# A change to a kernel

A Trainium2 kernel in raw Bass. Each change is traced through the code before it is run; then its result is given, and at the end why.

## The kernel

This version passes the check below. Parts that the changes do not touch are left out, as marked.

~~~python
from contextlib import ExitStack
import concourse.bass as bass
from concourse import mybir
P = 128
F32 = mybir.dt.float32
BF16 = mybir.dt.bfloat16
ALU = mybir.AluOpType
ACT = mybir.ActivationFunctionType
AX = mybir.AxisListType
RMAX = bass.bass_isa.ReduceOp.max
EPS = 1e-5
QP = 127.0
MIN_RANGE = 1e-6
MAGIC = 12582912.0
def gated_xattn_ffn(nc, x, ctx, ctxT, gates, cols, bp, b2, wk, bk_blocks, wk_blocks, bq_rows, w1T, w2T, out):
    B, N, D = x.shape
    HID = w1T.shape[1]
    NH = D // P
    NT = N // P
    KH = HID // P
    T = B * NT
    SCALE = float(D) ** -0.5
    PIECES = 8
    PW = NH * HID // PIECES
    SLOTS = 3
    CH = 4
    CW = KH // CH * N
    SPILLED = B - SLOTS
    MAXIMA = B * CH - 2 + 2 * KH // CH
    HEAD = P + 1
# ... lines 31 to 36 left out
    spill = nc.dram_tensor("spilled_hidden", (SPILLED * CH, P, CW), F32, kind="Internal").ap()
    with ExitStack() as es:
        def sb(name, shape, dt):
            return es.enter_context(nc.sbuf_tensor(name, shape, dt))
        def sem(name):
            return es.enter_context(nc.semaphore(name))
        X = sb("X", [P, B, NT, D], F32)
# ... lines 44 to 46 left out
        mid = sb("mid", [P, 3072], F32)
# ... lines 48 to 66 left out
        Z = sb("Z", [P, 2 * NH], F32)
# ... lines 68 to 82 left out
        def cut(n):
            place[0] += n
            assert place[0] <= 2 * CH * CW
            return flat[:, place[0] - n:place[0]]
# ... lines 87 to 95 left out
        ones = cut(P)
# ... lines 97 to 100 left out
        W2o = w2f[:, 1024:2048].rearrange("p (j e) -> p j e", e=P)
        bvb = w2f[:, 2048:3072].rearrange("p (j e) -> p j e", e=P)
        c_sb = w2f[:, 3072:3584]
        M_sb = [M0, w2f[:, 3584:4096].rearrange("p (h e) -> p h e", h=NH)]
        wk_rows = w2f[:, 0:1024].rearrange("p (j e) -> p j e", e=P)
        Rh = mid[:, 0:512]
        wkm = mid[:, 1024:1536]
        ksum = mid[:, 2048:2560].rearrange("p (h e) -> p h e", h=NH)
        bpt = mid[:, 2560:3072]
        xqT = mid[:, :].bitcast(BF16).rearrange("p (s k n) -> p s k n", s=SLOTS, k=NH)
        b2t = mid[:, 0:512]
        hq = w1q[:, :].rearrange("p (c k n) -> p c k n", c=CH, n=N)
        WQ, BQ, WV, BV = \
            [[colv[:, (4 * g + c) * NH:(4 * g + c + 1) * NH] for g in range(2)] for c in range(4)]
        WP = colv[:, 8 * NH:9 * NH]
        B1 = colv[:, 9 * NH:9 * NH + KH]
        PS = es.enter_context(nc.psum_tensor("PS", [P, 8, 512], F32))
        psG = PS[:, 0:2, 0:2 * HEAD].rearrange("p a (h e) -> p a h e", h=2)
        psR = PS[:, 0:2, :].rearrange("p a (h e) -> p (a h) e", e=P)
# ... lines 120 to 122 left out
        psC = PS[:, 4, :]
        def out_bank(b, i):
            return (5, 6, 7, b - (B - 2) if isinstance(b, int) and b >= B - 2 else 2)[i]
        H_BANK = [0, 1, 2, 3, 6, 7]
        def hidden_bank(s, h):
            return H_BANK[(KH * s + h) % len(H_BANK)]
        assert KH * SLOTS % len(H_BANK) == 0
        psX = PS[:, 4:6, :].bitcast(BF16).rearrange("p a (k n) -> p (a k) n", n=N)
        cols_in, gates_in, wk_in, bp_in, blocks_in, b2_in = (sem(n) for n in
            ("cols_in", "gates_in", "wk_in", "bp_in", "blocks_in", "b2_in"))
        x_in = [sem(f"x_in{s}") for s in range(2)]
        k_in = [sem(f"k_in{s}") for s in range(2)]
        cT_in = [sem(f"cT_in{s}") for s in range(2)]
        first_in = sem("first_in")
        row_done = sem("row_done")
        w1_in = [sem(f"w1_in{k}") for k in range(NH)]
        w2_in = [sem(f"w2_in{n}") for n in range(2)]
        zeroed = sem("zeroed")
        ident_ready = sem("ident_ready")
        consts = sem("consts")
        tanh_ready = sem("tanh_ready")
        setup = sem("setup")
        bn_done, ln_step, ln1_done, pow_done, nmr_done = (sem(n) for n in
            ("bn_done", "ln_step", "ln1_done", "pow_done", "nmr_done"))
        q_done, ks_step, g_done, sk_done, rh_done = (sem(n) for n in
            ("q_done", "ks_step", "g_done", "sk_done", "rh_done"))
        a_step, aT_done, L_done, r_done = (sem(n) for n in ("a_step", "aT_done", "L_done", "r_done"))
        gw_done, s_done, nb_done, exp_done = (sem(n) for n in ("gw_done", "s_done", "nb_done", "exp_done"))
        rz_done, rw_done, dg_done, t_done, tn_done, tl_done = (sem(n) for n in
            ("rz_done", "rw_done", "dg_done", "t_done", "tn_done", "tl_done"))
        m_done, c_done, csb_done, xc_done = (sem(n) for n in ("m_done", "c_done", "csb_done", "xc_done"))
        o_done, x2_done, nm_done, sq_done, mxd_done = (sem(n) for n in
            ("o_done", "x2_done", "nm_done", "sq_done", "mxd_done"))
        fence_done, ve_done, rstd_done = (sem(n) for n in ("fence_done", "ve_done", "rstd_done"))
        w1_step, w1y_done, w1q_done = (sem(n) for n in ("w1_step", "w1y_done", "w1q_done"))
        w1_all, w2_all, x_all, h_all = (sem(n) for n in ("w1_all", "w2_all", "x_all", "h_all"))
        w2_step, w2y_done, w2q_done = (sem(n) for n in ("w2_step", "w2y_done", "w2q_done"))
        xs_step, xs_pow, scales = (sem(n) for n in ("xs_step", "xs_pow", "scales"))
        y_done, xq_done, xT_done, xqT_done = (sem(n) for n in ("y_done", "xq_done", "xT_done", "xqT_done"))
        h_done, gelu_done, hm_done = (sem(n) for n in ("h_done", "gelu_done", "hm_done"))
# ... lines 163 to 169 left out
        def loads(b, s):
            return (b - s) * 8 + 16
        def squared(b):
            return q_sb.rearrange("p i h d -> p i (h d)") if isinstance(b, int) and b == B - 1 else sq_sb
        def on(b):
            return not isinstance(b, int) or 0 <= b < B
        def wait(eng, semaphore, n):
            if not isinstance(n, int) or n > 0:
                eng.wait_ge(semaphore, n)
        def steps(eng, body):
            for b in range(-2, 2):
                body(b, b % 2)
            with eng.Fori(0, (B - 4) // 2) as j:
                for s in range(2):
                    body(2 * j + 2 + s, s)
            for b in range(B - 2, B + 2):
                body(b, b % 2)
        def groups(eng, body):
            with eng.Fori(0, B // SLOTS) as j:
                for s in range(SLOTS):
                    body(SLOTS * j + s, s, j, False)
            for g in range(B // SLOTS * SLOTS, B):
                body(g, g % SLOTS, g // SLOTS, g == B - 1)
        def positions(eng, body):
            with eng.Fori(0, 2) as j:
                for k in range(SLOTS):
                    body(SLOTS * j + k, j * -SPILLED + (SPILLED + k), (SPILLED + k) % SLOTS, j,
                         j if k % 2 == 0 else j * -1 + 1)
            for p in range(2 * SLOTS, B):
                body(p, (p + SPILLED) % B, (p + SPILLED) % SLOTS, p // SLOTS, p % 2)
        def out_parts(p, i):
            return [(0, D // 2), (D // 2, D // 2)] if isinstance(p, int) and (p, i) == (B - 1, NT - 1) else [(0, D)]
        block = es.enter_context(nc.Block())
        @block.sync
        def _(sp):
            def load_x(b, s):
                wait(sp, bn_done, 4 * (b - 1))
                sp.dma_start(X[:, b, :, :], x_v[b]).then_inc(x_in[s], 16)
            def load_k(b, s):
                wait(sp, ks_step, 3 * (b - 1))
                wait(sp, g_done, b - 1)
                sp.dma_start(k_sb[s][:, :, :, 0:P],
                             ctx_v[b].rearrange("p i (h e) -> p i h e", h=NH)).then_inc(k_in[s], 16)
            def load_cT(b, s):
                wait(sp, o_done, 4 * (b - 1))
                sp.dma_start(cT_sb[s], ctxT[b]).then_inc(cT_in[s], 16)
            def load_w2(q):
                sp.wait_ge(w1q_done, q + 1)
                sp.dma_start(w_stage[:, bass.ds(q * PW, PW)].rearrange("p (k n) -> p k n", n=D),
                             w2_v[q]).then_inc(w2_in[2 * q // PIECES], 16)
# ... lines 220 to 232 left out
            def load_w1(k):
                sp.dma_start(w_stage.rearrange("p (k a n) -> p k a n", k=NH, n=PW)[:, k], w1_v[:, k]).then_inc(w1_in[k], 16)
# ... lines 235 to 277 left out
            for m, (i, a, n) in enumerate(parts):
                sp.wait_ge(out_done, NT * (B + 1) + m + 1)
                sp.dma_start(out_v[g, :, i, a:a + n], X[:, g, i, a:a + n]).then_inc(stored, 16)
            sp.wait_ge(stored, 16 * (B - 1 + len(parts)))
        @block.gpsimd
        def _(pool):
            for semaphore in [xqT_done, hm_done, product_done] + spilled + hq_used + [a for c in back_in for a in c]:
                pool.sem_inc(semaphore, 1)
            nc.gpsimd.memset(ident[:, :], 0.0).then_inc(zeroed, 1)
            nc.gpsimd.memset(L_sb[0:40, :, :], 0.0).then_inc(zeroed, 1)
            nc.gpsimd.memset(Rh[0:40, :], 0.0).then_inc(zeroed, 1)
            nc.gpsimd.memset(own[0:8, 0:1], 0.0).then_inc(zeroed, 1)
            nc.gpsimd.memset(own[0:8, 1:2], 1.0).then_inc(zeroed, 1)
            nc.gpsimd.memset(sel[:, 0:32], 0.0)
            nc.gpsimd.memset(sel[:, 32:40], 1.0)
            nc.gpsimd.memset(ones, 1.0)
            nc.gpsimd.memset(half[:, :], -0.5)
            nc.gpsimd.memset(PHALF, 0.5)
            for s in range(2):
                nc.gpsimd.memset(k_sb[s][:, :, :, P:HEAD], 1.0).then_inc(consts, 1)
            pool.wait_ge(zeroed, 5)
            nc.gpsimd.memset(own[0:4, 0:1], 1.0).then_inc(consts, 1)
            nc.gpsimd.memset(own[0:4, 1:2], 0.0).then_inc(consts, 1)
            nc.gpsimd.affine_select(out=ident[:, :], in_=ident[:, :], compare_op=ALU.not_equal, fill=1.0, base=0,
                                    pattern=[[-1, P]], channel_multiplier=1).then_inc(ident_ready, 1)
            def diagonals(b):
                wait(pool, t_done, b)
                pool.wait_ge(rw_done, b + 1)
                nc.gpsimd.tensor_tensor(pfence[:, :], half[:, 0:1], half[:, 0:1], ALU.add).then_inc(fence_done, 1)
                for j in range(2 * NH):
                    nc.gpsimd.tensor_scalar(dg_sb[:, j, :], ident[:, :], rw[:, j:j + 1], 1.0,
                                            ALU.mult, ALU.mult).then_inc(dg_done, 1)
            def add_row(b):
                pool.wait_ge(csb_done, b + 1)
                for i in range(NT // 2 if isinstance(b, int) and b == B - 1 else 0, NT):
                    nc.gpsimd.tensor_tensor(X[:, b, i, :], X[:, b, i, :], c_sb, ALU.add).then_inc(xc_done, 1)
            def rstd_x(b):
                pool.wait_ge(ln1_done, 2 * b + 2)
                wait(pool, q_done, 4 * b)
                wait(pool, fence_done, b - 1)
                nc.gpsimd.tensor_tensor(rstd1[:, :], ve1[:, :], half[:, 0:NT], ALU.pow).then_inc(pow_done, 1)
                pool.wait_ge(pow_done, b + 1)
                nc.gpsimd.tensor_tensor(nmr1[:, :], nmean1[:, :], rstd1[:, :], ALU.mult).then_inc(nmr_done, 1)
            def key_sum(b, s):
                pool.wait_ge(k_in[s], loads(b, s))
                wait(pool, sk_done, b)
                k = k_sb[s]
                nc.gpsimd.tensor_tensor(ksum, k[:, 0, :, 0:P], k[:, 1, :, 0:P], ALU.add).then_inc(ks_step, 1)
                for i in range(2, NT):
                    pool.wait_ge(ks_step, 3 * b + i - 1)
                    nc.gpsimd.tensor_tensor(ksum, ksum, k[:, i, :, 0:P], ALU.add).then_inc(ks_step, 1)
            def rstd_out(b):
                pool.wait_ge(ve_done, b + 1)
                nc.gpsimd.tensor_tensor(rstd[:, bass.ds(4 * b, 4)], ssq[:, bass.ds(4 * b, 4)], half[:, 0:4],
                                        ALU.pow).then_inc(rstd_done, 1)
            def step(b, s):
                if on(b) and not (isinstance(b, int) and b == B - 1):
                    diagonals(b)
                if on(b + 2):
                    rstd_x(b + 2)
                if on(b - 1):
                    add_row(b - 1)
                if on(b + 2):
                    key_sum(b + 2, s)
                if isinstance(b, int) and b == 1:
                    pool.wait_ge(w1_step, 5)
                    nc.gpsimd.partition_all_reduce(W1ALL, W1MAX, P, RMAX).then_inc(w1_all, 1)
                if on(b - 2):
                    rstd_out(b - 2)
            pool.wait_ge(consts, 4)
            pool.wait_ge(ident_ready, 1)
            steps(pool, step)
            pool.wait_ge(xs_step, 3)
            nc.gpsimd.partition_all_reduce(XALL, XMAX, P, RMAX).then_inc(x_all, 1)
            pool.wait_ge(x_all, 1)
            nc.gpsimd.tensor_tensor(XROOT, XALL, PHALF, ALU.pow).then_inc(xs_pow, 1)
            pool.wait_ge(w2_step, 5)
            nc.gpsimd.partition_all_reduce(W2ALL, W2MAX, P, RMAX).then_inc(w2_all, 1)
            pool.wait_ge(w2_step, 7)
            pool.wait_ge(mxd_done, B)
            for n, q in enumerate((3, 2, 0, 1)):
                w = w_stage[:, q * CW:(q + 1) * CW]
                nc.gpsimd.tensor_scalar(w, w, ISW2, MAGIC, ALU.mult, ALU.add).then_inc(w2y_done, 1)
                pool.wait_ge(w2y_done, n + 1)
                nc.gpsimd.tensor_scalar(w2q[:, q * CW:(q + 1) * CW], w, -MAGIC, 1.0,
                                        ALU.add, ALU.mult).then_inc(w2q_done, 1)
            pool.wait_ge(hs_step, 1)
            nc.gpsimd.partition_all_reduce(HALL, HMAX, P, RMAX).then_inc(h_all, 1)
            pool.wait_ge(b2_done, 1)
            def position(p, g, s, turn, par):
                xg = X[:, g, :, :]
                nc.gpsimd.tensor_tensor(xg, xg, b2t.rearrange("p (i d) -> p i d", i=1).to_broadcast([P, NT, D]),
                                        ALU.add).then_inc(xb_done, 1)
            positions(pool, position)
        @block.scalar
        def _(act):
            act.wait_ge(gates_in, 16)
            nc.scalar.activation(tg[:, :], tg[:, :], ACT.Tanh).then_inc(tanh_ready, 1)
            def squares(b):
                if not (isinstance(b, int) and b == B - 1):
                    wait(act, mxd_done, b)
                for i in range(NT):
                    act.wait_ge(nm_done, 4 * b + i + 1)
                    nc.scalar.activation(squared(b)[:, i, :], X[:, b, i, :], ACT.Square,
                                         bias=nmean[:, bass.ds(4 * b + i, 1)],
                                         accum_out=ssq[:, bass.ds(4 * b + i, 1)]).then_inc(sq_done, 1)
            def quantise_w1(q):
                w = w_stage[:, bass.ds(q * PW, PW)]
                nc.scalar.activation(w, w, ACT.Copy, scale=ISW1, bias=MAGIC).then_inc(w1y_done, 1)
                act.wait_ge(w1y_done, q + 1)
                nc.scalar.activation(w1q[:, bass.ds(q * PW, PW)], w, ACT.Copy, bias=-MAGIC).then_inc(w1q_done, 1)
            def weights_out(b):
                wait(act, c_done, b)
                wait(act, m_done, 4 * b)
                act.wait_ge(t_done, b + 1)
                nc.scalar.activation(Tn_sb[:, 0:NH, :], psT[:, 0:NH, :], ACT.Copy).then_inc(tn_done, 1)
            def local_out(b, s):
                wait(act, o_done, 4 * (b - 1))
                last = isinstance(b, int) and b == B - 1
                if last:
                    nc.scalar.activation(Tn_sb[:, NH:, :], psT[:, NH:, :], ACT.Copy).then_inc(tn_done, 1)
                for h in range(NH):
                    nc.scalar.activation(M_sb[s][:, h, :], psT[:, NH + h, :], ACT.Copy,
                                         scale=WV[1][:, h:h + 1]).then_inc(tl_done, 1)
                if not last:
                    nc.scalar.activation(Tn_sb[:, NH:, :], psT[:, NH:, :], ACT.Copy).then_inc(tn_done, 1)
            def left_rows(b):
                act.wait_ge(aT_done, b + 1)
                wait(act, r_done, b)
                for g in range(2):
                    nc.scalar.activation(L_sb[0:8, g, :], psA, ACT.Copy, scale=own[0:8, g:g + 1]).then_inc(L_done, 1)
            def normalise(b):
                act.wait_ge(nmr_done, b + 1)
                wait(act, g_done, b)
                for i in range(NT):
                    nc.scalar.activation(q_sb[:, i].rearrange("p h d -> p (h d)"), X[:, b, i, :], ACT.Identity,
                                         scale=rstd1[:, i:i + 1], bias=nmr1[:, i:i + 1]).then_inc(q_done, 1)
            def constant_row(b):
                wait(act, xc_done, 4 * b)
                act.wait_ge(c_done, b + 1)
                nc.scalar.activation(c_sb, psC, ACT.Copy).then_inc(csb_done, 1)
            def exponentials(b):
                wait(act, t_done, b)
                wait(act, rz_done, b)
                act.wait_ge(nb_done, b + 1)
                for j in range(2 * NH):
                    nc.scalar.activation(E_sb[:, j, :], S_sb[:, j, :], ACT.Exp, scale=SCALE, bias=nb[:, j:j + 1],
                                         accum_out=Z[:, j:j + 1]).then_inc(exp_done, 1)
            def step(b, s):
                if on(b - 2):
                    squares(b - 2)
                if on(b + 1):
                    left_rows(b + 1)
                if on(b):
                    weights_out(b)
                    local_out(b, s)
                if on(b + 2):
                    normalise(b + 2)
                if isinstance(b, int) and b == B - 2:
                    constant_row(b)
                if on(b + 1):
                    exponentials(b + 1)
                if isinstance(b, int) and b == B - 1:
                    quantise_w1(b - 2)
                if on(b) and not (isinstance(b, int) and b == B - 2):
                    constant_row(b)
                if isinstance(b, int) and b == 1:
                    act.wait_ge(w1_step, 7)
                if on(b - 2) and not (isinstance(b, int) and b >= B - 1):
                    quantise_w1(b - 2)
                if isinstance(b, int) and b == B + 1:
                    quantise_w1(PIECES - 2)
                    quantise_w1(PIECES - 1)
            steps(act, step)
            act.wait_ge(t_done, B)
# ... lines 453 to 468 left out
            for k in range(KH // CH):
                r = ring[:, (SPILLED % SLOTS) * CH, k * N:(k + 1) * N]
                nc.scalar.activation(r, r, ACT.Copy, scale=ISH, bias=MAGIC).then_inc(hy_done, 1)
            def chunk(s, turn, c):
                act.wait_ge(back_in[s][c], 16 * turn + 1)
                r = ring[:, s * CH + c, :]
                nc.scalar.activation(r, r, ACT.Copy, scale=ISH, bias=MAGIC).then_inc(hy_done, KH // CH)
            def position(p, g, s, turn, par):
                for c in range(1, CH):
                    chunk(s, turn, c)
                if not (isinstance(p, int) and p == B - 1):
                    n = (s + 1) % SLOTS
                    chunk(n, turn + (1 if n == SPILLED % SLOTS else 0), 0)
            positions(act, position)
        @block.vector
        def _(dve):
            V = nc.vector
            dve.sem_inc(out_done, 2 * NT)
            def statistics(b, s):
                if isinstance(b, int) and b == 0:
                    dve.wait_ge(first_in, 16)
                else:
                    dve.wait_ge(x_in[s], loads(b, s))
                for i in range(NT):
                    if isinstance(b, int) and b == 0 and i == 2:
                        dve.wait_ge(x_in[s], loads(b, s))
                    V.bn_stats(st[:, i, :], X[:, b, i, :]).then_inc(bn_done, 1)
            def moments(b, part):
                if part == 0:
                    wait(dve, nmr_done, b)
                    dve.wait_ge(bn_done, 4 * b + 4)
                    V.tensor_tensor(ln[:, 0], st[:, :, 1], st[:, :, 4], ALU.add).then_inc(ln_step, 1)
# ... lines 501 to 511 left out
            def key_rows(b):
                dve.wait_ge(sk_done, b + 1)
                wait(dve, r_done, b)
                V.tensor_tensor(Rh[32:40, :], PS[32:40, 4, :], wkm[32:40, :], ALU.mult).then_inc(rh_done, 1)
            def columns(b, part):
                if part == 0:
                    dve.wait_ge(g_done, b + 1)
                    wait(dve, aT_done, b)
                    for g in range(2):
                        V.tensor_tensor(acol[:, NH * g:NH * g + NH].rearrange("p (a h) -> p a h", a=2),
                                        psG[:, :, :, P], WQ[g].rearrange("p (a h) -> p a h", a=2),
                                        ALU.mult).then_inc(a_step, 1)
                else:
                    dve.wait_ge(a_step, 3 * b + 2)
                    V.tensor_tensor(acol[:, :], acol[:, :], nbq[:, :], ALU.add).then_inc(a_step, 1)
            def products(b):
                wait(dve, exp_done, 8 * b)
                for g in range(2):
                    V.tensor_tensor(S_sb[:, NH * g:NH * g + NH, :].rearrange("p (a h) e -> p a h e", a=2),
                                    psG[:, :, :, 0:P],
                                    W2o[:, NH * g:NH * g + NH, :].rearrange("p (a h) e -> p a h e", a=2),
                                    ALU.mult).then_inc(gw_done, 1)
            def scores(b):
                dve.wait_ge(r_done, b + 1)
                dve.wait_ge(gw_done, 3 * b + 2)
                V.tensor_copy(fence[:, :], nbq[:, 0:1]).then_inc(gw_done, 1)
                for j in range(2 * NH):
                    V.tensor_tensor_reduce(S_sb[:, j, :], S_sb[:, j, :], psR[:, j, :], 1.0, -3.0e38, ALU.add, ALU.max,
                                           mx[:, j:j + 1]).then_inc(s_done, 1)
                dve.wait_ge(s_done, 8 * b + 8)
                V.tensor_scalar(nb[:, :], mx[:, :], -SCALE, None, ALU.mult).then_inc(nb_done, 1)
            def largest_square(b):
                if isinstance(b, int) and b == B - 1:
                    for i in range(NT):
                        dve.wait_ge(sq_done, 4 * b + i + 1)
                        mm = V.tensor_reduce(mxd[:, 4 * b + i:4 * b + i + 1], squared(b)[:, i, :], AX.X, ALU.max)
                    mm.then_inc(mxd_done, 1)
                else:
                    dve.wait_ge(sq_done, 4 * b + 4)
                    V.tensor_reduce(mxd[:, bass.ds(4 * b, 4)], sq_sb, AX.X, ALU.max).then_inc(mxd_done, 1)
                V.tensor_scalar(ssq[:, bass.ds(4 * b, 4)], ssq[:, bass.ds(4 * b, 4)], 1.0 / D, EPS,
                                ALU.mult, ALU.add).then_inc(ve_done, 1)
            def w1_max(k):
                dve.wait_ge(w1_in[k], 16)
                V.tensor_reduce(w1max4[:, k:k + 1], w_stage[:, k * HID:(k + 1) * HID], AX.X, ALU.max,
                                apply_absolute_value=True).then_inc(w1_step, 1)
                if k == NH - 1:
                    dve.wait_ge(w1_step, 4)
                    V.tensor_reduce(W1MAX, w1max4, AX.X, ALU.max).then_inc(w1_step, 1)
            def w1_scale():
                dve.wait_ge(w1_all, 1)
                V.tensor_scalar(SW1, W1ALL, MIN_RANGE, 1.0 / QP, ALU.max, ALU.mult).then_inc(w1_step, 1)
                dve.wait_ge(w1_step, 6)
                V.reciprocal(ISW1, SW1).then_inc(w1_step, 1)
            def w2_max(k):
                dve.wait_ge(w2_in[k // 2], 16 * PIECES // 2)
                V.tensor_reduce(w2max4[:, k:k + 1], w_stage[:, k * CW:(k + 1) * CW], AX.X, ALU.max,
                                apply_absolute_value=True).then_inc(w2_step, 1)
            def weights(b):
                dve.wait_ge(exp_done, 8 * b + 8)
                V.reciprocal(rZ[:, :], Z[:, :]).then_inc(rz_done, 1)
                wait(dve, dg_done, 8 * b)
                dve.wait_ge(rz_done, b + 1)
                V.tensor_tensor(rw[:, :], rZ[:, :], wp2[:, :], ALU.mult).then_inc(rw_done, 1)
                if on(b - 2):
                    means(b - 2)
            def last_diagonals(b):
                dve.wait_ge(t_done, b)
                dve.wait_ge(rw_done, b + 1)
                for j in range(2 * NH):
                    V.tensor_scalar(dg_sb[:, j, :], ident[:, :], rw[:, j:j + 1], None, ALU.mult).then_inc(dg_done, 1)
            def last_rows(b):
                dve.wait_ge(csb_done, b + 1)
                for i in range(NT // 2):
                    V.tensor_tensor(X[:, b, i, :], X[:, b, i, :], c_sb, ALU.add).then_inc(row_done, 1)
            def add_product(b, tiles):
                for i in tiles:
                    if not (isinstance(b, int) and b == B - 1):
                        dve.wait_ge(xc_done, 4 * b + i + 1)
                    elif i < NT // 2:
                        dve.wait_ge(row_done, i + 1)
                    else:
                        dve.wait_ge(xc_done, 4 * b + i + 1 - NT // 2)
                    dve.wait_ge(o_done, 4 * b + i + 1)
                    V.scalar_tensor_tensor(X[:, b, i, :], PS[:, out_bank(b, i), :], 1.0, X[:, b, i, :], ALU.mult, ALU.add,
                                           accum_out=sums[:, bass.ds(4 * b + i, 1)]).then_inc(x2_done, 1)
                    if isinstance(b, int) and b == B - 1:
                        dve.wait_ge(x2_done, 4 * b + i + 1)
                        V.tensor_scalar(nmean[:, 4 * b + i:4 * b + i + 1], sums[:, 4 * b + i:4 * b + i + 1],
                                        -1.0 / D, None, ALU.mult).then_inc(nm_done, 1)
            def means(b):
                dve.wait_ge(x2_done, 4 * b + 4)
                V.tensor_scalar(nmean[:, bass.ds(4 * b, 4)], sums[:, bass.ds(4 * b, 4)],
                                -1.0 / D, None, ALU.mult).then_inc(nm_done, 4)
            def value_weights(b, s):
                dve.wait_ge(tn_done, 2 * b + 2)
                dve.wait_ge(tl_done, NH * b + NH)
                for h in range(NH):
                    V.scalar_tensor_tensor(M_sb[s][:, h, :], Tn_sb[:, h, :], WV[0][:, h:h + 1], M_sb[s][:, h, :],
                                           ALU.mult, ALU.add).then_inc(m_done, 1)
            def weight_constants():
                dve.wait_ge(cols_in, 16)
                dve.wait_ge(consts, 4)
                dve.wait_ge(wk_in, 16)
                for g in range(2):
                    for h in range(NH):
                        j = NH * g + h
                        V.tensor_scalar(W2o[:, j, :], wk_rows[:, j, :], WQ[g][:, h:h + 1], None, ALU.mult)
                        V.tensor_scalar(bvb[:, j, :], ones, BV[g][:, h:h + 1], None, ALU.mult)
                    V.tensor_scalar(nbq[:, NH * g:NH * g + NH], BQ[g], float(N), None, ALU.mult)
                dve.wait_ge(tanh_ready, 1)
                for g in range(2):
                    V.tensor_scalar(wp2[:, NH * g:NH * g + NH], WP, 2.0, tg[:, 0:1], ALU.mult, ALU.mult)
                dve.wait_ge(bp_in, 16)
                V.tensor_scalar(bpt, bpt, tg[:, 0:1], None, ALU.mult)
                dve.wait_ge(ident_ready, 1)
                V.tensor_copy(identb[:, :], ident[:, :]).then_inc(setup, 1)
            def step(b, s):
                if on(b):
                    weights(b)
                if isinstance(b, int) and b == B - 1:
                    last_diagonals(b)
                    add_product(b - 1, range(NT))
                    means(b - 1)
                    w2_max(0)
                    value_weights(b, s)
                    largest_square(b - 2)
                    return
                if isinstance(b, int) and b == B:
                    last_rows(b - 1)
                    add_product(b - 1, range(NT))
                    largest_square(b - 2)
                    return
                if on(b + 2):
                    statistics(b + 2, s)
                late = isinstance(b, int) and b == -1
                if on(b + 1):
                    columns(b + 1, 0)
                if on(b + 2) and not late:
                    moments(b + 2, 0)
                if on(b + 1):
                    columns(b + 1, 1)
                if on(b + 2) and not late:
                    moments(b + 2, 1)
                if on(b + 2) and not late:
                    moments(b + 2, 2)
                if on(b + 1):
                    key_rows(b + 1)
                if isinstance(b, int) and b == -2:
                    weight_constants()
                if on(b + 1):
                    products(b + 1)
                if late:
                    for part in range(3):
                        moments(b + 2, part)
                if on(b - 2):
                    largest_square(b - 2)
                if isinstance(b, int) and b in (-1, 0, 1):
                    w1_max({-1: 0, 0: 2, 1: 3}[b])
                if on(b + 1):
                    scores(b + 1)
                if isinstance(b, int) and b == -1:
                    w1_max(1)
                if on(b - 1):
                    add_product(b - 1, range(NT - 1))
                if on(b):
                    value_weights(b, s)
                if on(b - 1):
                    add_product(b - 1, range(NT - 1, NT))
                if isinstance(b, int) and b == 1:
                    w1_scale()
            steps(dve, step)
            dve.wait_ge(ve_done, B)
            V.reciprocal(sums[:, :], ssq[:, :]).then_inc(xs_step, 1)
            dve.wait_ge(mxd_done, B)
            dve.wait_ge(xs_step, 1)
            V.tensor_tensor(mxd[:, :], mxd[:, :], sums[:, :], ALU.mult).then_inc(xs_step, 1)
            dve.wait_ge(xs_step, 2)
            V.tensor_reduce(XMAX, mxd[:, :], AX.X, ALU.max).then_inc(xs_step, 1)
# ... lines 691 to 699 left out
            def quantise_x(g, s, turn):
# ... lines 701 to 706 left out
                def to_integers(i):
                    dve.wait_ge(y_done, 4 * g + i + 1)
                    V.tensor_scalar(xq[:, i * D:(i + 1) * D], yt[:, i, :], MAGIC, MAGIC, ALU.add,
                                    ALU.subtract).then_inc(xq_done, 1)
                first = isinstance(g, int) and g == 0
                for i in range(NT):
                    V.tensor_scalar(yt[:, i, :], X[:, g, i, :],
                                    nmean[:, bass.ds(4 * g + i, 1)], rstd[:, bass.ds(4 * g + i, 1)],
                                    ALU.add, ALU.mult).then_inc(y_done, 1)
                    if first and i > 0:
                        to_integers(i - 1)
                if first:
                    to_integers(NT - 1)
                else:
                    dve.wait_ge(y_done, 4 * g + 4)
                    V.tensor_scalar(xq, yt.rearrange("p i d -> p (i d)"), MAGIC, MAGIC, ALU.add,
                                    ALU.subtract).then_inc(xq_done, 4)
            def evacuate(g, s):
                dve.wait_ge(xT_done, g + 1)
                for n in range(2):
                    V.tensor_copy(xqT[:, s, 2 * n:2 * n + 2], psX[:, 2 * n:2 * n + 2]).then_inc(xqT_done, 1)
            def group_max(g, s, c):
                if isinstance(g, int) and g == B - 1 and c >= CH - 2:
                    for k in range(KH // CH):
                        n = (c - (CH - 2)) * (KH // CH) + k
                        dve.wait_ge(gelu_done, KH * B - 2 * KH // CH + n + 1 + len(H_BANK))
                        V.tensor_reduce(hmax[:, B * CH - 2 + n:B * CH - 1 + n],
                                        ring[:, s * CH + c, k * N:(k + 1) * N], AX.X, ALU.max,
                                        apply_absolute_value=True).then_inc(hm_done, 1)
                    return
                dve.wait_ge(gelu_done, KH * g + (c + 1) * KH // CH + len(H_BANK))
# ... lines 738 to 749 left out
            def group(g, s, turn, last):
                if not last:
                    quantise_x(g + 1, (s + 1) % SLOTS, turn + (s + 1) // SLOTS)
                group_max(g, s, 0)
                group_max(g, s, 1)
                if not last:
                    evacuate(g + 1, (s + 1) % SLOTS)
                group_max(g, s, 2)
                group_max(g, s, 3)
# ... lines 759 to 766 left out
            def finish(p, g, par):
                dve.wait_ge(xb_done, p + 1)
                for i in range(NT):
                    dve.wait_ge(product_done, NT * p + i + 2)
                    for a, n in out_parts(p, i):
                        xi = X[:, g, i, a:a + n]
                        V.scalar_tensor_tensor(xi, PS[:, par * NT + i, a:a + n], S2, xi,
                                               ALU.mult, ALU.add).then_inc(out_done, 1)
            def chunk(p, s, c):
                dve.wait_ge(hy_done, KH * p + (c + 1) * KH // CH)
                if c < CH - 1:
                    dve.wait_ge(hq_used[c], p + 1)
                else:
                    dve.wait_ge(product_done, NT * p + 1)
                V.tensor_scalar(hq[:, c].rearrange("p k n -> p (k n)"), ring[:, s * CH + c, :], MAGIC, None,
                                ALU.subtract).then_inc(hq_done, KH // CH)
            for k in range(KH // CH):
                dve.wait_ge(hy_done, k + 1)
                V.tensor_scalar(hq[:, 0, k], ring[:, (SPILLED % SLOTS) * CH, k * N:(k + 1) * N], MAGIC, None,
                                ALU.subtract).then_inc(hq_done, 1)
            for c in range(1, CH - 1):
                chunk(0, SPILLED % SLOTS, c)
# ... lines 789 to 791 left out
            def position(p, g, s, turn, par):
                chunk(p, s, CH - 1)
                if not (isinstance(p, int) and p == B - 1):
                    for c in range(CH - 1):
                        chunk(p + 1, (s + 1) % SLOTS, c)
                finish(p, g, par)
            positions(dve, position)
        @block.tensor
        def _(pe):
            def keep_warm(n, bank=2):
                for _ in range(n):
                    nc.tensor.matmul(PS[:, bank, 0:P], ident[:, :], ident[:, :], start=True, stop=True)
            pe.wait_ge(ident_ready, 1)
            keep_warm(8)
            pe.wait_ge(bn_done, 4)
# ... lines 807 to 812 left out
            def gram(b, s):
                pe.wait_ge(k_in[s], loads(b, s))
                if isinstance(b, int) and b == 1:
                    for n in range(2, 8, 2):
                        pe.wait_ge(s_done, n)
                        keep_warm(2)
                wait(pe, s_done, 8 * b)
                pe.wait_ge(q_done, 4 * b + 4)
                for h in range(NH):
                    for i in range(NT):
                        mm = nc.tensor.matmul(psG[:, h // 2, h % 2, :], q_sb[:, i, h, :], k_sb[s][:, i, h, :],
                                              start=(i == 0), stop=(i == NT - 1))
                mm.then_inc(g_done, 1)
            def key_sums(b):
                wait(pe, csb_done, b - 1)
                pe.wait_ge(ks_step, 3 * b + 3)
                nc.tensor.matmul(psK, sel, ksum.rearrange("p h e -> p (h e)"), start=True, stop=True).then_inc(sk_done, 1)
            def normalised(b):
                pe.wait_ge(dg_done, 8 * b + 8)
                wait(pe, tn_done, 2 * b)
                wait(pe, x2_done, 4 * (b - 1))
                for j in range(2 * NH):
                    mm = nc.tensor.matmul(psT[:, j, :], E_sb[:, j, :], dg_sb[:, j, :], start=True, stop=True)
                mm.then_inc(t_done, 1)
            def turn_columns(b):
                if isinstance(b, int) and b == 0:
                    pe.wait_ge(setup, 1)
                    pe.wait_ge(blocks_in, 64)
                    for n in range(3):
                        pe.wait_ge(a_step, n + 1)
                        keep_warm(1 + n)
                pe.wait_ge(rh_done, b + 1)
                pe.wait_ge(a_step, 3 * b + 3)
                nc.tensor.transpose(psA, acol[:, :], ident[:, :]).then_inc(aT_done, 1)
            def rank_terms(b):
                if isinstance(b, int) and b == 0:
                    pe.wait_ge(L_done, 1)
                    keep_warm(3)
                pe.wait_ge(L_done, 2 * b + 2)
                pe.wait_ge(gw_done, 3 * b + 2)
                for g in range(2):
                    mm = nc.tensor.matmul(PS[:, g, :], L_sb[0:40, g, :], Rh[0:40, :],
                                          start=True, stop=True)
                mm.then_inc(r_done, 1)
            def constant_row(b):
                pe.wait_ge(tn_done, 2 * b + 2)
                for h in range(NH):
                    c = psC[:, h * P:(h + 1) * P]
                    nc.tensor.matmul(c, ones[0:1, :], bpt[0:1, h * P:(h + 1) * P], start=True, stop=False)
                    for g in range(2):
                        mm = nc.tensor.matmul(c, bvb[:, NH * g + h, :], Tn_sb[:, NH * g + h, :],
                                              start=False, stop=(g == 1))
                mm.then_inc(c_done, 1)
            def value_product(b, s, tiles):
                pe.wait_ge(cT_in[s], loads(b, s))
                pe.wait_ge(m_done, 4 * b + 4)
                for i in tiles:
                    if i == 0:
                        wait(pe, x2_done, 4 * b)
                    if i == 3 and out_bank(b, 3) == 2:
                        pe.wait_ge(tn_done, 2 * (b + 1) + 1)
                    elif i == 3:
                        pe.wait_ge(s_done, 8 * B)
                    for h in range(NH):
                        mm = nc.tensor.matmul(PS[:, out_bank(b, i), h * P:(h + 1) * P], cT_sb[s][:, h, i, :], M_sb[s][:, h, :],
                                              start=True, stop=True)
                    mm.then_inc(o_done, 1)
            def step(b, s):
                if isinstance(b, int) and b == B - 1:
                    value_product(b - 1, 1 - s, range(NT))
                    normalised(b)
                    pe.wait_ge(tn_done, 2 * b + 1)
                    keep_warm(3, 1)
                    constant_row(b)
                    return
                if on(b + 1):
                    gram(b + 1, 1 - s)
                    key_sums(b + 1)
                if on(b):
                    normalised(b)
                if on(b + 1):
                    turn_columns(b + 1)
                if on(b - 1):
                    value_product(b - 1, 1 - s, range(1))
                if on(b + 1):
                    rank_terms(b + 1)
                early = isinstance(b, int) and b == B - 2
                if on(b - 1):
                    value_product(b - 1, 1 - s, range(1, 2))
                if early:
                    constant_row(b)
                if on(b - 1):
                    value_product(b - 1, 1 - s, range(2, NT))
                if on(b) and not early:
                    constant_row(b)
            steps(pe, step)
            def transposes(g, s):
                pe.wait_ge(xqT_done, 2 * g + 1)
                xq = ring[:, s * CH + 2, 0:CW // 2].bitcast(BF16).rearrange("p (i k d) -> p i k d", i=NT, k=NH)
                for i in range(NT):
                    pe.wait_ge(xq_done, 4 * g + i + 1)
                    for k in range(NH):
                        mm = nc.tensor.transpose(psX[:, k, i * P:(i + 1) * P], xq[:, i, k, :], identb[:, :])
                mm.then_inc(xT_done, 1)
# ... lines 917 to 974 left out
_OUT = ((8, 512, 512), "float32")
def kernel(**inputs):
# ... lines 977 to 981 left out
    B, N, D = v["x"].shape
    NH = D // P
    def vec(n):
        return v["L0_xattn_" + n]
    def col(a):
        return a.reshape(-1, P).T
    def blocks(a, c):
        m = np.zeros((2 * NH, NH, P), np.float32)
        for g, w in enumerate((a, c)):
            for h in range(NH):
                m[NH * g + h, h, :] = w.reshape(NH, P)[h]
        return m.reshape(2 * NH, D)
# ... lines 994 to 1011 left out
    args = [nc.dram_tensor(n, a.shape, mb.dt.from_np(a.dtype), kind="ExternalInput").ap() for n, a in arrays.items()]
    args.append(nc.dram_tensor("out_0", _OUT[0], mb.dt.from_np(np.dtype(_OUT[1])), kind="ExternalOutput").ap())
# ... lines 1014 to 1017 left out
~~~

## The check

Each version is built for the chip and then run in the instruction-level simulator with its race detector on. The run must end, and the outputs must be finite and agree with the reference within bounds. A version can fail by a data race, a semaphore race, a deadlock, NaN or inf, wrong values, a read of memory that it has not written, or a refusal by the build. The simulator fills memory that was never written with NaN and refuses most reads of bytes that still belong to an earlier tile.

## Change 1, to the kernel above

~~~diff
--- before.py
+++ after.py
@@ -107,6 +107,9 @@
         wkm = mid[:, 1024:1536]
         ksum = mid[:, 2048:2560].rearrange("p (h e) -> p h e", h=NH)
         bpt = mid[:, 2560:3072]
+        rest = mid[:, 512:1024]
+        parts = mid[:, 1536:1792].bitcast(BF16)
+        pick = mid[:, 1792:1856].bitcast(BF16)
         xqT = mid[:, :].bitcast(BF16).rearrange("p (s k n) -> p s k n", s=SLOTS, k=NH)
         b2t = mid[:, 0:512]
         hq = w1q[:, :].rearrange("p (c k n) -> p c k n", c=CH, n=N)
@@ -134,7 +137,6 @@
         k_in = [sem(f"k_in{s}") for s in range(2)]
         cT_in = [sem(f"cT_in{s}") for s in range(2)]
         first_in = sem("first_in")
-        row_done = sem("row_done")
         w1_in = [sem(f"w1_in{k}") for k in range(NH)]
         w2_in = [sem(f"w2_in{n}") for n in range(2)]
         zeroed = sem("zeroed")
@@ -150,7 +152,8 @@
         gw_done, s_done, nb_done, exp_done = (sem(n) for n in ("gw_done", "s_done", "nb_done", "exp_done"))
         rz_done, rw_done, dg_done, t_done, tn_done, tl_done = (sem(n) for n in
             ("rz_done", "rw_done", "dg_done", "t_done", "tn_done", "tl_done"))
-        m_done, c_done, csb_done, xc_done = (sem(n) for n in ("m_done", "c_done", "csb_done", "xc_done"))
+        m_done, c_done, row_done, high_done, rest_done, middle_done, parts_done = (sem(n) for n in
+            ("m_done", "c_done", "row_done", "high_done", "rest_done", "middle_done", "parts_done"))
         o_done, x2_done, nm_done, sq_done, mxd_done = (sem(n) for n in
             ("o_done", "x2_done", "nm_done", "sq_done", "mxd_done"))
         fence_done, ve_done, rstd_done = (sem(n) for n in ("fence_done", "ve_done", "rstd_done"))
@@ -293,13 +296,18 @@
             nc.gpsimd.memset(ones, 1.0)
             nc.gpsimd.memset(half[:, :], -0.5)
             nc.gpsimd.memset(PHALF, 0.5)
+            nc.gpsimd.memset(pick, 0.0).then_inc(zeroed, 1)
             for s in range(2):
                 nc.gpsimd.memset(k_sb[s][:, :, :, P:HEAD], 1.0).then_inc(consts, 1)
-            pool.wait_ge(zeroed, 5)
+            pool.wait_ge(zeroed, 6)
             nc.gpsimd.memset(own[0:4, 0:1], 1.0).then_inc(consts, 1)
             nc.gpsimd.memset(own[0:4, 1:2], 0.0).then_inc(consts, 1)
             nc.gpsimd.affine_select(out=ident[:, :], in_=ident[:, :], compare_op=ALU.not_equal, fill=1.0, base=0,
                                     pattern=[[-1, P]], channel_multiplier=1).then_inc(ident_ready, 1)
+            for m, n in enumerate((0, 64, 96)):
+                pool.wait_ge(consts, 4 + m)
+                pool.wait_ge(ident_ready, 1)
+                nc.gpsimd.memset(pick[n:n + 1, :], 1.0).then_inc(consts, 1)
             def diagonals(b):
                 wait(pool, t_done, b)
                 pool.wait_ge(rw_done, b + 1)
@@ -307,10 +315,6 @@
                 for j in range(2 * NH):
                     nc.gpsimd.tensor_scalar(dg_sb[:, j, :], ident[:, :], rw[:, j:j + 1], 1.0,
                                             ALU.mult, ALU.mult).then_inc(dg_done, 1)
-            def add_row(b):
-                pool.wait_ge(csb_done, b + 1)
-                for i in range(NT // 2 if isinstance(b, int) and b == B - 1 else 0, NT):
-                    nc.gpsimd.tensor_tensor(X[:, b, i, :], X[:, b, i, :], c_sb, ALU.add).then_inc(xc_done, 1)
             def rstd_x(b):
                 pool.wait_ge(ln1_done, 2 * b + 2)
                 wait(pool, q_done, 4 * b)
@@ -335,8 +339,6 @@
                     diagonals(b)
                 if on(b + 2):
                     rstd_x(b + 2)
-                if on(b - 1):
-                    add_row(b - 1)
                 if on(b + 2):
                     key_sum(b + 2, s)
                 if isinstance(b, int) and b == 1:
@@ -344,7 +346,7 @@
                     nc.gpsimd.partition_all_reduce(W1ALL, W1MAX, P, RMAX).then_inc(w1_all, 1)
                 if on(b - 2):
                     rstd_out(b - 2)
-            pool.wait_ge(consts, 4)
+            pool.wait_ge(consts, 7)
             pool.wait_ge(ident_ready, 1)
             steps(pool, step)
             pool.wait_ge(xs_step, 3)
@@ -412,10 +414,13 @@
                 for i in range(NT):
                     nc.scalar.activation(q_sb[:, i].rearrange("p h d -> p (h d)"), X[:, b, i, :], ACT.Identity,
                                          scale=rstd1[:, i:i + 1], bias=nmr1[:, i:i + 1]).then_inc(q_done, 1)
-            def constant_row(b):
-                wait(act, xc_done, 4 * b)
-                act.wait_ge(c_done, b + 1)
-                nc.scalar.activation(c_sb, psC, ACT.Copy).then_inc(csb_done, 1)
+            def high_part(b):
+                act.wait_ge(row_done, b + 1)
+                wait(act, o_done, 4 * b)
+                nc.scalar.activation(parts, c_sb, ACT.Copy).then_inc(high_done, 1)
+            def middle_part(b):
+                act.wait_ge(rest_done, b + 1)
+                nc.scalar.activation(parts[64:P, :], rest[64:P, :], ACT.Copy).then_inc(middle_done, 1)
             def exponentials(b):
                 wait(act, t_done, b)
                 wait(act, rz_done, b)
@@ -424,8 +429,12 @@
                     nc.scalar.activation(E_sb[:, j, :], S_sb[:, j, :], ACT.Exp, scale=SCALE, bias=nb[:, j:j + 1],
                                          accum_out=Z[:, j:j + 1]).then_inc(exp_done, 1)
             def step(b, s):
+                if isinstance(b, int) and b == B:
+                    middle_part(b - 1)
                 if on(b - 2):
                     squares(b - 2)
+                if on(b - 1) and not (isinstance(b, int) and b == B):
+                    middle_part(b - 1)
                 if on(b + 1):
                     left_rows(b + 1)
                 if on(b):
@@ -433,14 +442,12 @@
                     local_out(b, s)
                 if on(b + 2):
                     normalise(b + 2)
-                if isinstance(b, int) and b == B - 2:
-                    constant_row(b)
                 if on(b + 1):
                     exponentials(b + 1)
                 if isinstance(b, int) and b == B - 1:
                     quantise_w1(b - 2)
-                if on(b) and not (isinstance(b, int) and b == B - 2):
-                    constant_row(b)
+                if on(b):
+                    high_part(b)
                 if isinstance(b, int) and b == 1:
                     act.wait_ge(w1_step, 7)
                 if on(b - 2) and not (isinstance(b, int) and b >= B - 1):
@@ -580,18 +587,20 @@
                 dve.wait_ge(rw_done, b + 1)
                 for j in range(2 * NH):
                     V.tensor_scalar(dg_sb[:, j, :], ident[:, :], rw[:, j:j + 1], None, ALU.mult).then_inc(dg_done, 1)
-            def last_rows(b):
-                dve.wait_ge(csb_done, b + 1)
-                for i in range(NT // 2):
-                    V.tensor_tensor(X[:, b, i, :], X[:, b, i, :], c_sb, ALU.add).then_inc(row_done, 1)
+            def whole_row(b):
+                dve.wait_ge(c_done, b + 1)
+                wait(dve, high_done, b)
+                wait(dve, rest_done, b)
+                V.tensor_tensor(c_sb, psC, bpt, ALU.add).then_inc(row_done, 1)
+            def rest_of_row(b):
+                dve.wait_ge(high_done, b + 1)
+                wait(dve, parts_done, b)
+                V.tensor_tensor(rest[64:P, :], c_sb[64:P, :], parts[64:P, :], ALU.subtract).then_inc(rest_done, 1)
+            def low_part(b):
+                dve.wait_ge(middle_done, b + 1)
+                V.tensor_tensor(parts[96:P, :], rest[96:P, :], parts[96:P, :], ALU.subtract).then_inc(parts_done, 1)
             def add_product(b, tiles):
                 for i in tiles:
-                    if not (isinstance(b, int) and b == B - 1):
-                        dve.wait_ge(xc_done, 4 * b + i + 1)
-                    elif i < NT // 2:
-                        dve.wait_ge(row_done, i + 1)
-                    else:
-                        dve.wait_ge(xc_done, 4 * b + i + 1 - NT // 2)
                     dve.wait_ge(o_done, 4 * b + i + 1)
                     V.scalar_tensor_tensor(X[:, b, i, :], PS[:, out_bank(b, i), :], 1.0, X[:, b, i, :], ALU.mult, ALU.add,
                                            accum_out=sums[:, bass.ds(4 * b + i, 1)]).then_inc(x2_done, 1)
@@ -611,7 +620,7 @@
                                            ALU.mult, ALU.add).then_inc(m_done, 1)
             def weight_constants():
                 dve.wait_ge(cols_in, 16)
-                dve.wait_ge(consts, 4)
+                dve.wait_ge(consts, 7)
                 dve.wait_ge(wk_in, 16)
                 for g in range(2):
                     for h in range(NH):
@@ -629,8 +638,11 @@
             def step(b, s):
                 if on(b):
                     weights(b)
+                if on(b - 1) and not (isinstance(b, int) and b == B):
+                    rest_of_row(b - 1)
                 if isinstance(b, int) and b == B - 1:
                     last_diagonals(b)
+                    low_part(b - 1)
                     add_product(b - 1, range(NT))
                     means(b - 1)
                     w2_max(0)
@@ -638,12 +650,16 @@
                     largest_square(b - 2)
                     return
                 if isinstance(b, int) and b == B:
-                    last_rows(b - 1)
+                    whole_row(b - 1)
+                    rest_of_row(b - 1)
+                    low_part(b - 1)
                     add_product(b - 1, range(NT))
                     largest_square(b - 2)
                     return
                 if on(b + 2):
                     statistics(b + 2, s)
+                if on(b - 1):
+                    low_part(b - 1)
                 late = isinstance(b, int) and b == -1
                 if on(b + 1):
                     columns(b + 1, 0)
@@ -670,6 +686,8 @@
                     w1_max({-1: 0, 0: 2, 1: 3}[b])
                 if on(b + 1):
                     scores(b + 1)
+                if isinstance(b, int) and b == B - 2:
+                    whole_row(b)
                 if isinstance(b, int) and b == -1:
                     w1_max(1)
                 if on(b - 1):
@@ -678,6 +696,8 @@
                     value_weights(b, s)
                 if on(b - 1):
                     add_product(b - 1, range(NT - 1, NT))
+                if on(b) and not (isinstance(b, int) and b == B - 2):
+                    whole_row(b)
                 if isinstance(b, int) and b == 1:
                     w1_scale()
             steps(dve, step)
@@ -824,7 +844,7 @@
                                               start=(i == 0), stop=(i == NT - 1))
                 mm.then_inc(g_done, 1)
             def key_sums(b):
-                wait(pe, csb_done, b - 1)
+                wait(pe, row_done, b - 1)
                 pe.wait_ge(ks_step, 3 * b + 3)
                 nc.tensor.matmul(psK, sel, ksum.rearrange("p h e -> p (h e)"), start=True, stop=True).then_inc(sk_done, 1)
             def normalised(b):
@@ -858,10 +878,9 @@
                 pe.wait_ge(tn_done, 2 * b + 2)
                 for h in range(NH):
                     c = psC[:, h * P:(h + 1) * P]
-                    nc.tensor.matmul(c, ones[0:1, :], bpt[0:1, h * P:(h + 1) * P], start=True, stop=False)
                     for g in range(2):
                         mm = nc.tensor.matmul(c, bvb[:, NH * g + h, :], Tn_sb[:, NH * g + h, :],
-                                              start=False, stop=(g == 1))
+                                              start=(g == 0), stop=(g == 1))
                 mm.then_inc(c_done, 1)
             def value_product(b, s, tiles):
                 pe.wait_ge(cT_in[s], loads(b, s))
@@ -873,9 +892,12 @@
                         pe.wait_ge(tn_done, 2 * (b + 1) + 1)
                     elif i == 3:
                         pe.wait_ge(s_done, 8 * B)
+                    if i == 0:
+                        pe.wait_ge(parts_done, b + 1)
+                    nc.tensor.matmul(PS[:, out_bank(b, i), :], pick, parts, start=True, stop=False)
                     for h in range(NH):
                         mm = nc.tensor.matmul(PS[:, out_bank(b, i), h * P:(h + 1) * P], cT_sb[s][:, h, i, :], M_sb[s][:, h, :],
-                                              start=True, stop=True)
+                                              start=False, stop=(h == NH - 1))
                     mm.then_inc(o_done, 1)
             def step(b, s):
                 if isinstance(b, int) and b == B - 1:
~~~

### Trace

1. The diff in order.
 - Three new views of `mid`: `rest` 512:1024, `parts` 1536:1792 as 512 bf16, `pick` 1792:1856 as 128 bf16.
 - Semaphores: `csb_done` and `xc_done` go; `row_done` is reused; `high_done`, `rest_done`, `middle_done`, `parts_done` are new.
 - Pool: `pick` is zeroed, then rows 0, 64, 96 are set to 1; `zeroed` reaches 6 and `consts` 7. `add_row` goes.
 - Act: `constant_row` becomes `high_part` and `middle_part`.
 - Vector: `last_rows` goes; `whole_row`, `rest_of_row`, `low_part` come in.
 - Tensor: bias matmul into `psC` (bank 4) goes; each output bank starts with `pick` by `parts`.

2. Space in `mid`. Rh 0:512, wkm 1024:1536, ksum 2048:2560 and bpt 2560:3072 leave 512:1024 and 1536:2048. The new views fit without overlap. `xqT` covers all of `mid` later: slot 0 is 0:1024, slot 1 is 1024:2048. `evacuate` waits on `xT_done`, which TensorE raises only from `transposes`, after all value products. Matmuls complete in program order, so every read of `pick` and `parts` is over.

3. Startup counts. `zeroed`: five old increments plus `pick`, matching `wait_ge(zeroed, 6)`. `consts`: 2 from `k_sb`, 2 from `own`, then one for each row. The loop waits 4, 5, 6 before its memsets, and reaches 7. Vector waits for 7 before weight constants. TensorE sees `pick` through `parts_done`, which follows that wait. The one-row starts 0, 64 and 96 are quadrant starts.

4. Values. `bvb` is ones times a column, so every row of `psC` is the same row. `whole_row` adds `bpt`. Is `bpt` filled on every partition? The load is in left-out lines, and so is the shape of `bp`. The printed `V.tensor_scalar(bpt, bpt, tg[:, 0:1], ...)` reads all 128 rows, so an unwritten row would already be read; equality of the rows stays unseen. Given equal rows: row 0 of `parts` holds bf16(c); `rest[64:P]` holds c minus that; `parts[64:P]` becomes bf16(rest); `parts[96:P]` becomes rest minus middle. `pick` sums rows 0, 64 and 96, which is high + middle + low, about fp32 accuracy. Other rows are finite and multiplied by zero.

5. PSUM bits. Per tile, `matmul(PS[:, out_bank(b, i), :], pick, parts, start=True, stop=False)` writes all 512 columns on 128 partitions, clearing and then setting every bit. The four h matmuls have `start=False` and add. Columns of h = 0..2 never receive a stop flag; the Trainium skill says `last_mm` behaves as 0x0, so the sums are right. In `constant_row`, `start=(g == 0)` for each h clears bits of finished column groups only; g = 1 adds on the bits just set. Both operands of the new matmul are bf16, fp32 out, one bank.

6. Write/read order on `parts`, `rest`, `c_sb`, for row b.
 - `whole_row(b)` waits `c_done` b+1, `high_done` b and `rest_done` b: both readers of the old `c_sb` are done.
 - `high_part(b)` waits `row_done` b+1 and `o_done` 4b: TensorE has finished all four tiles with the old `parts`.
 - `rest_of_row(b)` waits `high_done` b+1 and `parts_done` b; the latter follows `middle_done` b, so Act has finished reading the old `rest`.
 - `middle_part(b)` waits `rest_done` b+1, which follows the reads of high in rows 64 up.
 - `low_part(b)` waits `middle_done` b+1; value product waits `parts_done` b+1.
 The chain from `parts_done` back reaches `high_done`, so rows 0:64 are covered too.

7. Bank 4. Vector now reads `psC` instead of Act. `key_sums(b+1)` waits `row_done` b, so `whole_row(b-1)` is over before bank 4 is written. `constant_row(b)` follows. The last one, b = B-1, has no `key_sums` in its step. Can it overwrite row B-2 under the Vector read? `value_product(B-2, ...)` comes first and waits `parts_done` B-1, which is after `whole_row(B-2)`. Closed. `psK` is read by `key_rows(b+1)`; `turn_columns` waits `rh_done` before TensorE reaches `constant_row(b)`. The definition of `psA` is left out; its reader raises `L_done`, awaited in `rank_terms` before `constant_row`.

8. Removed waits. `xc_done` ordered pool's writes to `X` against `add_product`; pool no longer writes `X` there. Normalise reads of `X[:, b]` precede `gram(b)` through `q_done`, and hence `o_done`. Act's `xc_done` wait guarded only `c_sb`, now replaced. Pool's `diagonals`, `rstd_x` and `key_sum` keep their own waits. The late w2q writes over `c_sb` wait `mxd_done` B, after all users.

9. Deadlock, first trips and middle. At b = 0, `high_part(0)` needs `row_done` 1, raised at the end of Vector step 0, where `c_done` 1 needs Act's `tn_done` 2, earlier in Act's step 0. At b = 1: `rest_of_row(0)` needs `high_done` 1 from Act step 0. `middle_part(0)` is next on Act. `low_part(0)` precedes `columns(2, 0)`, and `gram(2)` is first on TensorE. At middle b, `squares(b-2)` before `middle_part(b-1)` needs `nm_done`, raised by `means(b-2)` inside `weights(b)`, before `rest_of_row`. TensorE's tile 0 then gets `parts_done` b, and `left_rows(b+1)` comes after `middle_part(b-1)` without a loop. The Act wait `w1_step` 7 at b = 1 comes after `high_part(1)`, whose row precedes `w1_scale`.

10. Deadlock, tail. Step B-2: TensorE runs `constant_row(B-2)` after tile 1, needing only `tn_done`; Vector's `whole_row(B-2)` after `scores` gets `c_done` B-1, then adds products. `high_part(B-2)` needs `o_done` 4(B-2): tile 3 needs only `tn_done` 2(B-2)+1. Step B-1: `low_part(B-2)`, after `rest_of_row` and `last_diagonals`, needs Act's `middle_part(B-2)`, which comes after `squares(B-3)`; these two are fed by `rest_of_row(B-2)` and `means(B-3)`, both earlier on Vector. Step B: `whole_row(B-1)`, `high_part(B-1)` at the end of Act step B-1, `rest_of_row`, then `middle_part(B-1)`, placed before `squares(B-2)`, then `low_part`, then TensorE's last product. Each producer precedes its consumer; no cycle.

11. Bank order of the added matmul: it sits after the `x2_done`, `tn_done` and `s_done` waits of each tile, so it cannot enter bank 5, 2, 0 or 1 early. Legality: `whole_row` has one PSUM input; the two-SBUF-input instructions start in the same quadrant (64 or 96); bf16 outputs go to SBUF only. Other users of the removed semaphores in left-out lines cannot be seen.

12. Weighing. No fault is found in the printed lines. The riskiest new access is TensorE's read of `parts`, written in three stages by two engines; `pe.wait_ge(parts_done, b + 1)` and `wait(act, o_done, 4 * b)` close both directions. Remaining doubts are the unseen fill of `bpt` and the stop flags. The forecast is a pass.

Verdict before the run: it passes the check (chance of passing: 80 in 100).

### Result

The version passed the check. It also gave the right result on a Trainium2 chip.

## Why change 1 passed

A near version failed with a data race:

~~~text
RaceCondition: Serialization hazard (Pool instruction with Q7 core 4 writing SBUF partitions 64-79 then Pool instruction with Q7 core 0 writing SBUF partitions 64-79): the earlier instruction is Pool instruction #17 and engine Pool is only synchronized with Pool instructions through #15 when the current instruction issues; two Q7 cores both reading, or both writing, the same 16 SBUF partitions at the same time can corrupt data and hang the Pool engine (seen on trn2 hardware). Make the Pool engine wait for the earlier instruction's completion before it issues the current one.
Earlier instruction:
[cut]
~~~

From that version to this one:

~~~diff
--- before.py
+++ after.py
@@ -301,10 +301,12 @@
                 nc.gpsimd.memset(k_sb[s][:, :, :, P:HEAD], 1.0).then_inc(consts, 1)
             pool.wait_ge(zeroed, 6)
-            for n in (0, 64, 96):
-                nc.gpsimd.memset(pick[n:n + 1, :], 1.0).then_inc(consts, 1)
             nc.gpsimd.memset(own[0:4, 0:1], 1.0).then_inc(consts, 1)
             nc.gpsimd.memset(own[0:4, 1:2], 0.0).then_inc(consts, 1)
             nc.gpsimd.affine_select(out=ident[:, :], in_=ident[:, :], compare_op=ALU.not_equal, fill=1.0, base=0,
                                     pattern=[[-1, P]], channel_multiplier=1).then_inc(ident_ready, 1)
+            for m, n in enumerate((0, 64, 96)):
+                pool.wait_ge(consts, 4 + m)
+                pool.wait_ge(ident_ready, 1)
+                nc.gpsimd.memset(pick[n:n + 1, :], 1.0).then_inc(consts, 1)
             def diagonals(b):
                 wait(pool, t_done, b)
~~~

The easiest place to break is the startup block on Pool. The change adds memsets of one row at partitions 0, 64 and 96. Counted from the operand's start partition, `pick[64:65]` is written by Q7 core 0, while a full-height memset reaches partitions 64-79 with core 4. Two cores then write the same 16 partitions, and Pool's program order does not order them.

The near version issued the three memsets straight after `pool.wait_ge(zeroed, 6)`. Its message names a core 4 write and then a core 0 write of partitions 64-79, with Pool synchronized only through #15 while the earlier instruction is #17. The `zeroed` wait does not cover the two full-height `k_sb` memsets, which increment `consts`; the earlier instruction is likely the second of them, since the message text is cut before naming it.

In this version the row memsets come after the `own` memsets and `affine_select`. `pool.wait_ge(consts, 4 + m)` with m = 0 needs all four earlier `consts` increments, so both `k_sb` memsets are complete. `pool.wait_ge(ident_ready, 1)` covers the full-height `affine_select`. For m = 1 and 2 the wait for 5 and 6 also orders each row memset after the previous one. The rule comes from the message; the skill page on consecutive Pool instructions agrees that order on the queue is no barrier.

The trace in hindsight. The forecast was right. Steps 6, 7 and 10 closed the handoffs of `parts`, `c_sb` and bank 4, and the tail order; the run agrees. Step 3 recounted the startup totals correctly (6, then 4, 5, 6, reaching 7) but treated the waits as counting only. It did not say that they keep Q7 core 0 off partitions that another core is still writing, which is the risk the near version met. Step 12 likewise named `parts` as the riskiest access. Steps 4, 7 and 11 leaned partly on left-out lines: the fill of `bpt`, the definitions of `psK` and `psA`, and other users of the removed semaphores. The result settles the `bpt` rows and the stop flags for this kernel, in the simulator and on the chip.

To carry over. When a change adds Pool writes that start at a partition other than 0, count the Q7 cores from that start and check that Pool waits for the completion of every earlier Pool instruction in which another core writes the same 16 partitions, even one that touches another buffer.
